# A change to a kernel

A Trainium2 kernel in raw Bass. Each change is traced through the code before it is run; then its result is given, and at the end why.

## The kernel

This version passes the check below. Parts that the changes do not touch are left out, as marked.

~~~python
import numpy as np
import concourse.bass as bass
from concourse import mybir
from contextlib import ExitStack
F32, I32, F16, BF16 = mybir.dt.float32, mybir.dt.int32, mybir.dt.float16, mybir.dt.bfloat16
ALU, ACT = mybir.AluOpType, mybir.ActivationFunctionType
def gnn_kernel(nc, x, src, dst, edge_attr, W, b, w1, b1, w2, b2, wg, bg, wu, bu, out):
    P = 128
    N, D = x.shape
    E = src.shape[0]
    DE = edge_attr.shape[1]
    K = P - 2
    GT = 4
    T_REAL = -(-E // K)
    T = -(-T_REAL // (2 * GT)) * 2 * GT
    G = T // GT
    STEPS = G // 2
    R = 5
    RSTEPS = G // R
    assert RSTEPS * R == G
    SLOTS = T * P
    LAST_ROWS = E - (T_REAL - 1) * K
    NODE_GROUP = GT * P
    NG = -(-N // NODE_GROUP)
    NG_LAST_P = (N - (NG - 1) * NODE_GROUP) // GT
    PAIRS = NG // 2
    assert NG % 2 == 0 and 2 * STEPS == PAIRS + 1 and (N - (NG - 1) * NODE_GROUP) % GT == 0
    HI = -(-N // P)
# ... lines 29 to 32 left out
    EPS = 1e-5
# ... lines 34 to 40 left out
    x1_tab = dram("x1_tab", (SLOTS + N, D), F32)
    def slots_of(tab, g):
        return tab[bass.ds(g * (GT * P), GT * P), :].rearrange("(t s) d -> s t d", s=P)
    def nodes_of(tab, g, base=0, parts=P):
        return tab[bass.ds(g * NODE_GROUP + base, parts * GT), :].rearrange("(p j) d -> p (j d)", j=GT)
    ctx = ExitStack()
    with ctx:
        def sb(name, shape, dt=F32):
            return ctx.enter_context(nc.sbuf_tensor(name, shape, dt))
        def sem(name):
            return ctx.enter_context(nc.semaphore(name))
        bank = [ctx.enter_context(nc.psum_tensor(f"bank{i}", [P, 512], F32)) for i in range(8)]
        ident = sb("ident", [P, P])
        before = sb("before", [P, P])
# ... lines 55 to 58 left out
        iota_h = sb("iota_h", [P, HI], F16)
# ... lines 60 to 65 left out
        w2sb, wux, wua = sb("w2sb", [P, D]), sb("wux", [P, D]), sb("wua", [P, D])
# ... lines 67 to 71 left out
        plain_h = sb("plain_h", [P, D])
# ... lines 73 to 77 left out
        rows = sb("rows", [P, 6, 2, P])
# ... lines 79 to 94 left out
        hi_i, hi_f, lo_f = sb("hi_i", [P, T], I32), sb("hi_f", [P, T]), sb("lo_f", [P, T])
        hot_lo, hot_hi = sb("hot_lo", [P, 2, GT, P], F16), sb("hot_hi", [P, 2, GT, HI], F16)
# ... lines 97 to 100 left out
        part = sb("part", [P, 2, T])
# ... lines 102 to 104 left out
        s_consts, s_mask0, s_load, s_idx_ld, s_chain = (sem(n) for n in ("s_consts", "s_mask0", "s_load", "s_idx_ld", "s_chain"))
        s_prefill, s_pe0, s_act0 = (sem(n) for n in ("s_prefill", "s_pe0", "s_act0"))
        s_wt = sem("s_wt")
        s_keys, s_tab = sem("s_keys"), sem("s_tab")
        s_hot, s_hot_used = sem("s_hot"), sem("s_hot_used")
        s_pool_turn = sem("s_pool_turn")
        s_act_turn = sem("s_act_turn")
        mark = {}
        room = sb("room", [P, 38 * GT * D])
        taken = [0, 0]
        def view(area, slots, *shape):
            lo = taken[area]
            taken[area] += slots
            assert taken[area] <= 38
            v_ = room[:, lo * GT * D:(lo + slots) * GT * D]
            if shape[0] == "rows":
                return v_.rearrange("p (u e) -> p u e", u=slots)
            if shape[0] == "tiles":
                return v_.rearrange("p (t d) -> p t d", d=D)
            return v_.rearrange("p (u t d) -> p u t d", u=slots, t=GT)
        xs, axs = view(0, 2, "groups"), view(0, 2, "groups")
        tabs = sb("tabs", [P, 2, GT, 2])
        ids_h, ids_a, ids_c = (sb(f"ids_{n}", [P, 2, GT], I32) for n in "hac")
# ... lines 128 to 142 stand in the diff
        sA_xs, sA_tab = ([sem(f"a_{n}{u}") for u in range(2)] for n in ("xs", "tab"))
        s_carry0, s_carry1, s_cst0, s_cst1, s_cpe0, s_cpe1 = (sem(n) for n in ("s_carry0", "s_carry1", "s_cst0", "s_cst1", "s_cpe0", "s_cpe1"))
# ... lines 145 to 152 stand in the diff
        turned = sb("turned", [P, 4, GT * P])
        csT, cdT, ceT = turned[:, 0:2, :], turned[:, 2:4, :], sb("ceT", [DE, 2, GT * P])
        per = 2 * GT * P
# ... lines 156 to 158 left out
        sC = {n: sem("c_" + n) for n in ("ids", "cfl", "T", "sT", "dT", "eT", "H", "h", "G", "g", "M", "m", "part", "partev")}
        sC_xs, sC_xd, sC_ea, sC_st = ([sem(f"c_{n}{u}") for u in range(2)] for n in ("xs", "xd", "ea", "st"))
        dms, dkey, dS, dxd, daT, dh, dz, dout = bxs, bkey, bS, bxd, baT, bh, bz, bx1
        dxT = turned[:, 0:3, :]
        sD = {n: sem("d_" + n) for n in ("ids", "S", "A", "Aev", "T", "Tev", "O", "h", "z", "out")}
        sD_ms, sD_key, sD_xd, sD_st = ([sem(f"d_{n}{u}") for u in range(R)] for n in ("ms", "key", "xd", "st"))
        block = ctx.enter_context(nc.Block())
        def steps(eng, body, count=STEPS):
            body(0)
# ... lines 168 to 175 stand in the diff
        def back3(u):
            return next(d for d in range(1, R + 1) if AT[(u - d) % R] == AT[u])
        class Chain:
            def __init__(self, eng, semaphore, share=0):
# ... lines 180 to 200 stand in the diff
            link = prep.link
            nc.vector.memset(dst_i[:, :, :], int(NO_KEY))
            nc.vector.memset(src_i[:, :, :], 0)
# ... lines 204 to 211 left out
            link(nc.vector.memset(rows[:, :, :, :], 0.0))
# ... lines 213 to 280 left out
            nc.vector.tensor_scalar(idx_out[:, :], cols[:, QB, :], SKIP, None, ALU.add)
            inv_sqrt(prep, rdst[:, :], tmp_c[:, :], half_c[:, :], scr_c[:, :])
            link(nc.vector.tensor_tensor(rdst[:, :], rdst[:, :], valid[:, :], ALU.mult))
# ... lines 284 to 286 left out
            nc.vector.tensor_scalar(bias3[:, :, :], bias_part[:, :, :], third_m[:, 0:1], None, ALU.mult)
            link(nc.vector.tensor_tensor(bias_rest[:, :, :], bias_in[:, :, :], bias_part[:, :, :], ALU.subtract))
            for n in (1, 2):
                link(nc.vector.tensor_copy(bias_part[:, :, :], bias_rest[:, :, :]))
                for w in range(4):
                    nc.vector.scalar_tensor_tensor(bias3[:, w, :], bias_part[:, w, :], third_m[:, n:n + 1], bias3[:, w, :], ALU.mult, ALU.add)
                link(nc.vector.tensor_tensor(bias_rest[:, :, :], bias_rest[:, :, :], bias_part[:, :, :], ALU.subtract))
            v.wait_ge(s_wt, 1)
# ... lines 295 to 310 stand in the diff
                return ins
            def normalize(nm, at, dest, z, n):
                for t in range(n):
# ... lines 314 to 365 stand in the diff
            nc.vector.tensor_scalar(tab[:, 4, :], tab[:, 0, :], 1.0, None, ALU.max)
            link(nc.vector.tensor_scalar(tab[:, 7, :], node_i[:, :], float(SLOTS), None, ALU.add))
            inv_sqrt(prep, tab[:, 5, :], tab[:, 4, :], tab[:, 8, :], tab[:, 6, :])
            v.wait_ge(s_pe0, 5)
            link(nc.vector.tensor_copy(tab[:, 1, :], bank[6][:, 0:HI]))
            link(nc.vector.tensor_tensor_scan(tab[:, 2, :], ones[:, 0:HI], tab[:, 1, :], 0.0, ALU.mult, ALU.add))
            link(nc.vector.tensor_tensor(tab[:, 3, :], tab[:, 2, :], tab[:, 1, :], ALU.subtract))
            link(nc.vector.tensor_tensor(tab[:, 3, :], tab[:, 3, :], bank[5][:, 0:HI], ALU.add))
            link(nc.vector.tensor_scalar(tab_i[:, :], tab[:, 3, :], 0.5 - K / 2, 1.0 / K, ALU.add, ALU.mult))
            link(nc.vector.tensor_copy(tab[:, 6, :], tab_i[:, :]))
            link(nc.vector.scalar_tensor_tensor(tab[:, 3, :], tab[:, 6, :], float(P - K), tab[:, 3, :], ALU.mult, ALU.add))
            link(nc.vector.tensor_tensor(tab[:, 6, :], tab[:, 3, :], tab[:, 7, :], ALU.subtract))
            link(nc.vector.scalar_tensor_tensor(tab[:, 6, :], tab[:, 0, :], 0.0, tab[:, 6, :], ALU.is_gt, ALU.mult))
            link(nc.vector.tensor_tensor(tab[:, 6, :], tab[:, 6, :], tab[:, 7, :], ALU.add))
# ... lines 380 to 383 left out
            for w in range(2):
                nc.vector.tensor_copy(tab_out[:, 0:full, :, w], bank[4 + w][:, 0:full * P].rearrange("p (c l) -> p c l", c=full))
# ... lines 386 to 395 stand in the diff
                    if not first(s):
                        v.wait_ge(sA["part"], g - 1)
                    nc.vector.tensor_copy(idx_x1[:, bass.ds(g * GT, GT)], tabs[:, u, :, 1])
                    chain.link(nc.vector.tensor_tensor(weight0[0:K, bass.ds(g * GT, GT)], tabs[0:K, u, :, 0],
                                                       rdst[0:K, bass.ds(g * GT, GT)], ALU.mult))
                    nc.vector.tensor_tensor(flw[:, u, :, :], firstlast[:, bass.ds(g * GT, GT), :],
# ... lines 402 to 408 stand in the diff
                nc.vector.tensor_tensor(chain_a[:, 0, 1:T], lk, wh[:, 0:T - 1], ALU.mult)
                nc.vector.tensor_tensor(chain_b[:, 0, 1:T], lk, part[:, 1, 0:T - 1], ALU.mult)
                nc.vector.tensor_tensor(chain_a[:, 1, 0:T - 1], lk, wh[:, 1:T], ALU.mult)
                link(nc.vector.tensor_tensor(chain_b[:, 1, 0:T - 1], lk, part[:, 0, 1:T], ALU.mult))
                nc.vector.tensor_tensor_scan(carry[:, 0, 1:T], chain_a[:, 0, 1:T], chain_b[:, 0, 1:T], 0.0, ALU.mult, ALU.add)
                link(nc.vector.tensor_tensor_scan(carry[:, 1, 0:T - 1][:, ::-1], chain_a[:, 1, 0:T - 1][:, ::-1],
                                                  chain_b[:, 1, 0:T - 1][:, ::-1], 0.0, ALU.mult, ALU.add))
                v.sem_inc(s_cpe, 1)
                v.wait_ge(s_cpe, 2)
                nc.vector.tensor_copy(carry_rows[:, :, :, :].rearrange("p a c d -> p (a c d)"), bank[6][:, :]).then_inc(s_carry, 1)
            carries(sA["partev"], s_cpe0, s_carry0)
            def select(S, keys, weights, s, u, s_key, s_used, s_out):
# ... lines 421 to 423 left out
                for t in range(GT):
                    at = g * GT + t
# ... lines 426 to 428 left out
            def edge_layer(keys, S, weights, xd, h, z, dest, sem_of, s_key, s_xd, xd_count, s_st, st_count, s_done):
                def residual(s, u):
# ... lines 431 to 434 left out
                    nc.vector.tensor_tensor(z[:, u, :, :], xd[:, u, :, :], h[:, u, :, :], ALU.add).then_inc(sem_of["z"], 1)
# ... lines 436 to 438 left out
                def step(s, ahead=True):
# ... lines 440 to 448 left out
                    if behind:
                        chain.link(statistics(s - 1, R - 1))
                        sums(norm_e, 0, R * GT)
                        for u in range(R):
                            if not (isinstance(s, int) and s == 1):
                                v.wait_ge(s_st[u], st_count * (s - 1))
                            normalize(norm_e, u * GT, dest[:, u, :, :], z[:, u, :, :], GT).then_inc(s_done, 1)
# ... lines 456 to 461 left out
            chain = Chain(v, sem("s_chain_b"), share=16)
            edge_layer(bkey, bS, weight0, bxd, bh, bz, bx1, sB, sB_key, sB_xd, 64, sB_st, 16, sB["x1"])
            def product_c(g, u, n):
# ... lines 465 to 468 left out
                nc.vector.scalar_tensor_tensor(cm[:, u, :, :].rearrange("p t d -> p (t d)"), cg[:, u, :, :].rearrange("p t d -> p (t d)"),
                                               1.0, bank[5][:, :], ALU.add, ALU.mult).then_inc(sC["m"], 1)
            def step_c(s):
                for u in range(2):
                    g = s * 2 + u
                    if not first(s):
                        v.wait_ge(sC["part"], g - 1)
                    nc.vector.tensor_tensor(cfl[:, u, :, :], firstlast[:, bass.ds(g * GT, GT), :],
                                            weight1[:, bass.ds(g * GT, GT)].unsqueeze(2).to_broadcast([P, GT, 2]),
                                            ALU.mult).then_inc(sC["cfl"], 1)
                    v.wait_ge(sC["T"], g + 1)
                    if not first(s):
                        v.wait_ge(sC["G"], g - 1)
# ... lines 482 to 490 left out
            product_c(G - 1, 1, STEPS - 1)
            carries(sC["partev"], s_cpe1, s_carry1)
            chain = Chain(v, sem("s_chain_d"), share=16)
            edge_layer(dkey, dS, weight1, dxd, dh, dz, dout, sD, sD_key, sD_xd, 16, sD_st, 64, sD["out"])
        @block.scalar
        def _(act):
            def turn():
                act.sem_inc(s_act_turn, 1)
            act.wait_ge(s_load, 16 * 15)
            nc.scalar.activation(plain_h[:, :], bias_in[:, B_B, :], ACT.Tanh).then_inc(s_act0, 1)
            def keep_part(g, u, s_part, s_partev, b0):
                act.wait_ge(s_part, g + 1)
# ... lines 503 to 529 stand in the diff
                nc.scalar.activation(bh[:, u, :, :].rearrange("p t d -> p (t d)"), bank[3 + AT[u]][:, :], ACT.Tanh).then_inc(sB["h"], 1)
            def step_b(s):
                for u in range(R):
                    g = s * R + u
                    act.wait_ge(sB["A"], g + 1)
                    free(act, sB["O"], g, back3(u))
                    nc.scalar.activation(baT[:, AT[u], :], bank[AT[u]][:, :], ACT.Copy).then_inc(sB["Aev"], 1)
                    if not (first(s) and u == 0):
# ... lines 538 to 540 left out
            with act.Fori(2, RSTEPS) as s:
                step_b(s)
            tanh_b(G - 1, R - 1)
            def gates_c(g, u):
# ... lines 545 to 548 left out
                nc.scalar.activation(chT[:, u, :], bank[3][:, :], ACT.Silu, bias=b1c[:, 0:1]).then_inc(sC["h"], 1)
                act.wait_ge(sC["G"], g + 1)
                if not early:
                    act.wait_ge(sC["m"], g - 1)
                nc.scalar.activation(cg[:, u, :, :].rearrange("p t d -> p (t d)"), bank[4][:, :], ACT.Tanh, scale=0.5).then_inc(sC["g"], 1)
            def step_c(s):
                for u in range(2):
                    g = s * 2 + u
                    act.wait_ge(sC["T"], g + 1)
                    if not first(s):
                        act.wait_ge(sC["G"], g - 1)
                    nc.scalar.activation(csT[:, u, :], bank[0][:, :], ACT.Copy).then_inc(sC["sT"], 1)
                    nc.scalar.activation(ceT[:, u, :], bank[2][0:DE, :], ACT.Copy).then_inc(sC["eT"], 1)
# ... lines 562 to 572 left out
            def silu_d(g, u):
                act.wait_ge(sD["O"], g + 1)
                free(act, sD["z"], g, R)
                nc.scalar.activation(dh[:, u, :, :].rearrange("p t d -> p (t d)"), bank[6 + u % 2][:, :], ACT.Silu).then_inc(sD["h"], 1)
            def step_d(s):
                for u in range(R):
# ... lines 579 to 581 left out
                    nc.scalar.activation(dxT[:, AT[u], :], bank[3 + AT[u]][:, :], ACT.Copy).then_inc(sD["Tev"], 1)
                    act.wait_ge(sD["A"], g + 1)
                    nc.scalar.activation(daT[:, AT[u], :], bank[AT[u]][:, :], ACT.Copy).then_inc(sD["Aev"], 1)
# ... lines 585 to 592 left out
        def _(pe):
            mm = nc.tensor.matmul
            def transpose(dest, src_, parts=P):
                return nc.tensor.transpose(dest, src_, ident[0:parts, 0:parts])
# ... lines 597 to 600 left out
            for c in range(2):
                for n, col in enumerate((scan_lo[:, c, K - 1:K], scan_hi[:, c, 0:1], tile_flags[:, c, 0:1], tile_flags[:, c, 1:2])):
                    at = (n % 2) * 2 * P + c * P
# ... lines 604 to 609 left out
            mm(bank[3][:, :], ones[0:1, 0:P], line[0:1, 2:4, :].rearrange("o a b -> o (a b)"), start=True, stop=True).then_inc(s_pe0, 1)
            pe.wait_ge(s_chain, mark["rows"])
            for n in range(6):
                transpose(bank[n][:, 0:P], rows[:, n, 0, :])
                ins = transpose(bank[n][:, P:T], rows[0:T - P, n, 1, :], T - P)
            ins.then_inc(s_pe0, 1)
            mm(bank[7][:, 0:HI], zerosb[:, 0:P], zerosb[:, 0:HI], start=True, stop=False)
            pe.wait_ge(s_chain, mark["weights"])
            def bias_mm(dest, n):
# ... lines 619 to 648 stand in the diff
            mm(bank[6][:, 0:HI], ones[:, 0:P], tab[:, 0, :], start=True, stop=True).then_inc(s_pe0, 1)
            pe.wait_ge(s_chain, mark["tab"])
            for c in range(HC):
                n = min(P, HI - c * P)
                for w, q in enumerate((5, 6)):
# ... lines 654 to 662 stand in the diff
                    pe.wait_ge(sA["flw"], g + 1)
                    if not first(s):
                        pe.wait_ge(sA["partev"], g - 1)
# ... lines 666 to 672 stand in the diff
                    for c in range(2):
                        ins = transpose(bank[6][:, (2 * a + c) * P:(2 * a + c + 1) * P], carry[:, a, c * P:(c + 1) * P])
                ins.then_inc(s_cpe, 1)
            carry_mm(s_cpe0)
            def out_b(g, u):
# ... lines 678 to 681 left out
                for t in range(GT):
                    ins = mm(o[:, tile_at(t)], baT[:, AT[u], tile_at(t)], WT[:, :], start=False, stop=t == GT - 1)
                ins.then_inc(sB["O"], 1)
# ... lines 685 to 700 left out
            pe.wait_ge(sB["h"], G)
# ... lines 702 to 718 left out
            def messages_c(g, u):
# ... lines 720 to 726 left out
                mm(bank[3][:, :], w1e[:, :], ceT[:, u, :], start=False, stop=True).then_inc(sC["H"], 1)
# ... lines 728 to 734 left out
                ins.then_inc(sC["G"], 1)
# ... lines 736 to 742 left out
            def part_c(g, u):
                pe.wait_ge(sC["m"], g + 1)
                pe.wait_ge(sC["cfl"], g + 1)
                if not (isinstance(g, int) and g < 2):
                    pe.wait_ge(sC["partev"], g - 1)
                for t in range(GT):
                    ins = mm(bank[6 + u][:, 2 * t:2 * t + 2], cm[:, u, t, :], cfl[:, u, t, :], start=t == 0, stop=t == GT - 1)
                ins.then_inc(sC["part"], 1)
# ... lines 751 to 766 left out
            pe.wait_ge(sC["partev"], G)
            carry_mm(s_cpe1)
            def out_d(g, u):
                pe.wait_ge(sD["Tev"], g + 1)
# ... lines 771 to 777 left out
                ins.then_inc(sD["O"], 1)
# ... lines 779 to 800 left out
        def _(sp):
# ... lines 802 to 808 left out
            with nc.allow_non_contiguous_dma(reason="one key per tile"):
                pairs = ((prev_i[1:P, 0:1], K - 1, P - 1), (prev_i[0:C1_TILES, 1:2], P * K - 1, C1_TILES),
                         (next_i[:, 0:1], K, P), (next_i[0:C1_TILES - 1, 1:2], (P + 1) * K, C1_TILES - 1))
                for tile, at, n in pairs:
                    sp.dma_start(tile, dst[at:at + (n - 1) * K + 1].unsqueeze(1)[::K, :]).then_inc(s_idx_ld, 16)
            for tile, ap in ((Wsb[:, :], W), (w1s[:, :], w1[0:D, :]), (w1d[:, :], w1[D:2 * D, :]), (w1e[:, :], w1[2 * D:, :]),
                             (wgs[:, :], wg[0:D, :]), (wgd[:, :], wg[D:2 * D, :]), (wge[:, :], wg[2 * D:, :]),
                             (w2sb[:, :], w2), (wux[:, :], wu[0:D, :]), (wua[:, :], wu[D:, :]),
                             (b1c[:, :], b1.unsqueeze(1))):
                sp.dma_start(tile, ap).then_inc(s_load, 16)
            for n, ap in ((B_B, b), (B_B2, b2), (B_BG, bg), (B_BU, bu)):
                sp.dma_start(bias_in[:, n, :], ap.unsqueeze(0).to_broadcast([P, D])).then_inc(s_load, 16)
# ... lines 821 to 855 stand in the diff
                         tab_out[:, 0:full, :, :].rearrange("p c l w -> p c (l w)")).then_inc(s_tab, 16)
            sp.dma_start(node_tab[full * P * P:HI * P, :].rearrange("(p l) w -> p (l w)", l=P),
                         tab_out[0:HI - full * P, full, :, :].rearrange("p l w -> p (l w)")).then_inc(s_tab, 16)
            for u in range(2):
                sp.wait_ge(sH_st[u], 16 * STEPS)
            def load_a(s, u):
# ... lines 862 to 881 stand in the diff
                    sp.dma_start(src_feat.rearrange("(t s) d -> t s d", s=P)[c * P:c * P + n, K + side, :],
                                 carry_rows[0:n, side, c, :]).then_inc(s_cst0, 16)
            sp.wait_ge(s_cst0, 64)
            sp.wait_ge(s_keys, 32)
            def load_b(s, u):
                g = s * R + u
                free(sp, sB["S"], g, R)
                sp.dma_start(bkey[:, u, :], key_rows[bass.ds(g * GT, GT), :].rearrange("t s -> (t s)").unsqueeze(0)
                             .to_broadcast([P, GT * P])).then_inc(sB_key[u], 16)
                free(sp, sB["A"], g, R)
                sp.dma_start(bxs[:, u, :, :], slots_of(src_feat, g)).then_inc(sB_xs[u], 16)
            def store_b(s, u):
                g = s * R + u
                sp.wait_ge(sB["x1"], g + 1)
                sp.dma_start(slots_of(x1_tab, g), bx1[:, u, :, :]).then_inc(sB_st[u], 16)
# ... lines 897 to 910 left out
            def load_c(s, u):
# ... lines 912 to 914 left out
                sp.dma_start(cxd[:, u, :, :], slots_of(x1_tab, g)).then_inc(sC_xd[u], 16)
                at = g * (GT * K)
                if isinstance(g, int) and g == G - 1:
                    full = T_REAL - 1 - g * GT
                    sp.dma_start(cea[0:K, u, 0:full, :],
                                 edge_attr[at:at + full * K, :].rearrange("(t i) d -> i t d", i=K)).then_inc(sC_ea[u], 16)
                    sp.dma_start(cea[0:LAST_ROWS, u, full, :], edge_attr[at + full * K:E, :]).then_inc(sC_ea[u], 16)
                else:
                    sp.dma_start(cea[0:K, u, :, :],
                                 edge_attr[bass.ds(at, GT * K), :].rearrange("(t i) d -> i t d", i=K)).then_inc(sC_ea[u], 16)
# ... lines 925 to 941 left out
            for u in range(2):
                sp.wait_ge(sC_st[u], 16 * STEPS)
# ... lines 944 to 949 left out
            def load_d(s, u):
                g = s * R + u
                free(sp, sD["S"], g, R)
                sp.dma_start(dkey[:, u, :], key_rows[bass.ds(g * GT, GT), :].rearrange("t s -> (t s)").unsqueeze(0)
                             .to_broadcast([P, GT * P])).then_inc(sD_key[u], 16)
                free(sp, sD["A"], g, R)
                sp.dma_start(dms[:, u, :, :], slots_of(messages, g)).then_inc(sD_ms[u], 16)
            def load_residual_d(s, u):
                g = s * R + u
                free(sp, sD["z"], g, R)
                sp.dma_start(dxd[:, u, :, :], slots_of(x1_tab, g)).then_inc(sD_xd[u], 16)
# ... lines 961 to 974 left out
        def _(pool):
# ... lines 976 to 984 left out
            nc.gpsimd.affine_select(out=before[:, :], in_=ones[:, 0:P], pattern=[[1, P]], compare_op=ALU.is_gt,
                                    fill=0.0, base=0, channel_multiplier=-1).then_inc(s_consts, 1)
            def turn():
                pool.sem_inc(s_pool_turn, 1)
            def take_ids(ids, idx, s, u, s_ids, n=2):
                g = s * n + u
                nc.gpsimd.tensor_copy(ids[:, u, :], idx[:, bass.ds(g * GT, GT)]).then_inc(s_ids, 1)
                pool.wait_ge(s_ids, g + 1)
                turn()
            def gather(dest, table, ids, u, t, s_done):
                nc.gpsimd.indirect_dma_start(dest, None, table, bass.IndirectOffsetOnAxis(ap=ids[:, u, t:t + 1], axis=0)
                                             ).then_inc(s_done, 16)
            pool.wait_ge(s_chain, mark["deg"])
            def step_h(s):
                for u in range(2):
                    if not first(s):
                        pool.wait_ge(sH_st[u], 16 * s)
                        turn()
                    take_ids(ids_h, idx_src, s, u, s_hids)
                    for t in range(GT):
                        gather(xs[:, u, t, :], x[:, :], ids_h, u, t, sH_xs[u])
            steps(pool, step_h)
            pool.wait_ge(s_tab, 32)
            def step_a(s):
                for u in range(2):
                    if not first(s):
                        pool.wait_ge(sA["flw"], s * 2 + u - 1)
                        turn()
                    take_ids(ids_a, idx_src, s, u, sA["ids"])
                    for t in range(GT):
                        gather(tabs[:, u, t, :], node_tab[:, :], ids_a, u, t, sA_tab[u])
            steps(pool, step_a)
            def step_b(s):
                for u in range(R):
                    if not first(s):
                        pool.wait_ge(sB["z"], s * R + u - R + 1)
                        turn()
                    take_ids(ids_b, idx_dst, s, u, sB["ids"], R)
                    for t in range(GT):
                        gather(bxd[:, u, t, :], x[:, :], ids_b, u, t, sB_xd[u])
# ... lines 1025 to 1031 stand in the diff
                        pool.wait_ge(sC["T"], s * 2 + u - 1)
                        turn()
                    take_ids(ids_c, idx_x1, s, u, sC["ids"])
# ... lines 1035 to 1041 stand in the diff
                        pool.wait_ge(sD_st[u], 64 * s)
                        turn()
                    take_ids(ids_d, idx_out, s, u, sD["ids"], R)
                    pool.wait_ge(sD["out"], s * R + u + 1)
                    turn()
                    for t in range(GT):
                        nc.gpsimd.indirect_dma_start(out[:, :], bass.IndirectOffsetOnAxis(ap=ids_d[:, u, t:t + 1], axis=0),
                                                     dout[:, u, t, :], None, bounds_check=N - 1, oob_is_err=False
                                                     ).then_inc(sD_st[u], 16)
            steps(pool, step_d, RSTEPS)
# ... lines 1052 to 1067 left out
~~~

## The check

Each version is built for the chip and then run in the instruction-level simulator with its race detector on. The run must end, and the outputs must be finite and agree with the reference within bounds. A version can fail by a data race, a semaphore race, a deadlock, NaN or inf, wrong values, a read of memory that it has not written, or a refusal by the build. The simulator fills memory that was never written with NaN and refuses most reads of bytes that still belong to an earlier tile. The race detector takes semaphore waits and drains, with what follows from them, as order. Queue order serves between TensorE's matmuls and transposes, except in the row-tile case below; on another engine it does not order a compute instruction's write after an earlier compute instruction's read, whatever the distance. It also counts as data races, when nothing orders them, two engines on one PSUM bank and 32-partition quadrant, reads included; two matmuls from different row tiles of one tiling mode into one bank and quadrant; and two Pool instructions in which different Q7 cores both read or both write the same 16 partitions, the cores being counted from each operand's start partition. A wait on an engine's compute instruction covers its earlier compute instructions. Most reads of SBUF or PSUM bytes last written under another tensor's name are refused, padding included.

## Change 1, to the kernel above

~~~diff
--- before.py
+++ after.py
@@ -128,15 +128,17 @@
         ids_b, ids_d = (sb(f"ids_{n}", [P, R, GT], I32) for n in "bd")
         flw = sb("flw", [P, 2, GT, 2])
         PT = 2 * GT
-        nx, nz, nx1, nh, nout = (view(0, 2, "tiles") for _ in range(5))
-        nx1T = view(0, 2, "rows")
+        nx, nz, nx1, nh, nz2, nout = ([view(0, 2, "tiles") for _ in range(2)] for _ in range(6))
+        nx1T = [view(0, 2, "rows") for _ in range(2)]
         class Norm:
             def __init__(self, name, n):
                 self.st = sb(name + "_st", [P, n, 6])
                 self.tmp = sb(name + "_tmp", [P, 4, n])
                 self.mean, self.var, self.mhalf, self.rstd = (sb(name + t, [P, n]) for t in ("_mean", "_var", "_mhalf", "_rstd"))
+        shift_n = sb("shift_n", [P, 2 * PT])
         norm_n, norm_e = Norm("norm_n", 2 * PT), Norm("norm_e", R * GT)
-        sN = {n: sem("n_" + n) for n in ("nx", "z1", "x1", "T", "Tev", "O", "h", "z2", "out", "x1st", "outst")}
+        sN = {n: sem("n_" + n) for n in ("z1", "norm", "x1", "T", "Tev", "O", "h", "z2", "out")}
+        sN_x, sN_x1st, sN_outst = ([sem(f"n_{n}_{q}") for q in range(2)] for n in ("x", "x1st", "outst"))
         sH_xs, sH_st = ([sem(f"h_{n}{u}") for u in range(2)] for n in ("xs", "st"))
         s_hids = sem("h_ids")
         sA = {n: sem("a_" + n) for n in ("ids", "flw", "part", "partev")}
@@ -145,8 +147,8 @@
         AT = (0, 1, 0, 1, 2)
         bx1, bz, bh = view(1, R, "groups"), view(1, R, "groups"), view(1, R, "groups")
         baT = view(1, 3, "rows")
-        bS, bxs, bxd = view(1, R, "groups"), view(1, R, "groups"), view(1, R, "groups")
-        bkey = view(1, R, "rows")
+        bS, bxs = view(1, R, "groups"), view(1, R, "groups")
+        bkey, bxd = view(1, R, "rows"), view(1, R, "groups")
         sB = {n: sem("b_" + n) for n in ("ids", "S", "A", "Aev", "O", "h", "z", "x1")}
         sB_xs, sB_key, sB_xd, sB_st = ([sem(f"b_{n}{u}") for u in range(R)] for n in ("xs", "key", "xd", "st"))
         cxs, cxd, cea = sb("cxs", [P, 2, GT, D]), sb("cxd", [P, 2, GT, D]), sb("cea", [P, 2, GT, DE])
@@ -168,8 +170,28 @@
             with eng.Fori(1, count - 1) as s:
                 body(s)
             body(count - 1)
+        assert STEPS % 2 == 1 and PAIRS == 2 * STEPS - 1
+        HALF = STEPS // 2
+        def steps_h(eng, body):
+            body(0, 0, 0)
+            body(1, 0, 1)
+            body(2, 1, 0)
+            with eng.Fori(1, HALF) as i:
+                body(i * 2 + 1, i, 1)
+                body(i * 2 + 2, i + 1, 0)
+        def steps_a(eng, body):
+            body(0, HALF, 1)
+            body(1, HALF + 1, 0)
+            body(2, HALF + 1, 1)
+            with eng.Fori(1, HALF - 1) as i:
+                body(i * 2 + 1, i + HALF + 1, 0)
+                body(i * 2 + 2, i + HALF + 1, 1)
+            body(STEPS - 2, 2 * HALF, 0)
+            body(STEPS - 1, 2 * HALF, 1)
         def first(s):
             return isinstance(s, int) and s == 0
+        def before_pair(k, n):
+            return isinstance(k, int) and k < n
         def free(eng, semaphore, g, back):
             if not (isinstance(g, int) and g < back):
                 eng.wait_ge(semaphore, g - back + 1)
@@ -180,21 +202,23 @@
                 self.eng, self.semaphore, self.share, self.base, self.used = eng, semaphore, share, 0, 0
             def begin(self, s):
                 self.base, self.used = s * self.share, 0
-            def link(self, ins):
+            def link(self, ins, beside=None, n=0):
                 self.used += 1
                 ins.then_inc(self.semaphore, 1)
+                if beside is not None:
+                    beside(n)
                 self.eng.wait_ge(self.semaphore, self.base + self.used)
             def end(self):
                 assert self.used <= self.share, self.used
                 if self.used < self.share:
                     self.eng.sem_inc(self.semaphore, self.share - self.used)
-        def inv_sqrt(chain, y, v_, mhalf, tmp):
+        def inv_sqrt(chain, y, v_, mhalf, tmp, beside=None, n=0):
             nc.vector.tensor_scalar(mhalf, v_, -0.5, None, ALU.mult)
-            chain.link(nc.vector.tensor_scalar(y.bitcast(I32), v_.bitcast(I32), -0.5, float(0x5F3759DF), ALU.mult, ALU.add))
-            for _ in range(3):
-                chain.link(nc.vector.tensor_tensor(tmp, y, y, ALU.mult))
-                chain.link(nc.vector.tensor_tensor(tmp, tmp, mhalf, ALU.mult))
-                chain.link(nc.vector.scalar_tensor_tensor(y, tmp, 1.5, y, ALU.add, ALU.mult))
+            chain.link(nc.vector.tensor_scalar(y.bitcast(I32), v_.bitcast(I32), -0.5, float(0x5F3759DF), ALU.mult, ALU.add), beside, n)
+            for i in range(3):
+                chain.link(nc.vector.tensor_tensor(tmp, y, y, ALU.mult), beside, n + 3 * i + 1)
+                chain.link(nc.vector.tensor_tensor(tmp, tmp, mhalf, ALU.mult), beside, n + 3 * i + 2)
+                chain.link(nc.vector.scalar_tensor_tensor(y, tmp, 1.5, y, ALU.add, ALU.mult), beside, n + 3 * i + 3)
         @block.vector
         def _(v):
             prep = Chain(v, s_chain)
@@ -295,16 +319,16 @@
             link(nc.vector.tensor_copy(WT[:, :], bank[6][:, 0:P]))
             mark["weights"] = prep.used
             v.wait_ge(s_act0, 1)
-            def sums(nm, lo, hi):
+            def sums(nm, lo, hi, beside=lambda i: None):
                 tmp, st = nm.tmp, nm.st
                 nc.vector.tensor_tensor(tmp[:, 0, lo:hi], st[:, lo:hi, 1], st[:, lo:hi, 4], ALU.add)
                 nc.vector.tensor_tensor(tmp[:, 1, lo:hi], st[:, lo:hi, 1], st[:, lo:hi, 4], ALU.subtract)
-                chain.link(nc.vector.tensor_tensor(tmp[:, 2, lo:hi], st[:, lo:hi, 2], st[:, lo:hi, 5], ALU.add))
+                chain.link(nc.vector.tensor_tensor(tmp[:, 2, lo:hi], st[:, lo:hi, 2], st[:, lo:hi, 5], ALU.add), beside, 0)
                 nc.vector.tensor_scalar(nm.mean[:, lo:hi], tmp[:, 0, lo:hi], 0.5, None, ALU.mult)
-                chain.link(nc.vector.scalar_tensor_tensor(tmp[:, 3, lo:hi], tmp[:, 1, lo:hi], D / 4.0, tmp[:, 1, lo:hi], ALU.mult, ALU.mult))
-                chain.link(nc.vector.tensor_tensor(tmp[:, 3, lo:hi], tmp[:, 3, lo:hi], tmp[:, 2, lo:hi], ALU.add))
-                chain.link(nc.vector.tensor_scalar(nm.var[:, lo:hi], tmp[:, 3, lo:hi], 1.0 / D, EPS, ALU.mult, ALU.add))
-                inv_sqrt(chain, nm.rstd[:, lo:hi], nm.var[:, lo:hi], nm.mhalf[:, lo:hi], tmp[:, 0, lo:hi])
+                chain.link(nc.vector.scalar_tensor_tensor(tmp[:, 3, lo:hi], tmp[:, 1, lo:hi], D / 4.0, tmp[:, 1, lo:hi], ALU.mult, ALU.mult), beside, 1)
+                chain.link(nc.vector.tensor_tensor(tmp[:, 3, lo:hi], tmp[:, 3, lo:hi], tmp[:, 2, lo:hi], ALU.add), beside, 2)
+                chain.link(nc.vector.tensor_scalar(nm.var[:, lo:hi], tmp[:, 3, lo:hi], 1.0 / D, EPS, ALU.mult, ALU.add), beside, 3)
+                inv_sqrt(chain, nm.rstd[:, lo:hi], nm.var[:, lo:hi], nm.mhalf[:, lo:hi], tmp[:, 0, lo:hi], beside, 4)
             def stats(nm, at, z, n):
                 for t in range(n):
                     ins = nc.vector.bn_stats(nm.st[:, at + t, :], z[:, t, :])
@@ -314,52 +338,53 @@
                     ins = nc.vector.tensor_scalar(dest[:, t, :], z[:, t, :], nm.mean[:, at + t:at + t + 1],
                                                   nm.rstd[:, at + t:at + t + 1], ALU.subtract, ALU.mult)
                 return ins
-            def nodes(k, k_first=False, k_last=False):
-                here, there = not k_last, not k_first
+            def nodes(j, q, here=True, beside=lambda i: None):
+                k = j * 2 + q
+                there = not before_pair(k, 2)
                 if here:
-                    v.wait_ge(sN["nx"], 32 * (k + 1))
+                    v.wait_ge(sN_x[q], 32 * (j + 1))
                     if there:
-                        v.wait_ge(sN["x1"], k)
-                    chain.link(nc.vector.tensor_tensor(nz[:, :, :], nx[:, :, :],
-                                                       plain_h[:, :].unsqueeze(1).to_broadcast([P, PT, D]), ALU.add))
-                    v.sem_inc(sN["z1"], 1)
-                    last = stats(norm_n, 0, nz, PT)
+                        v.wait_ge(sN["x1"], k - 1)
+                    nc.vector.tensor_tensor(nz[q], nx[q], plain_h[:, :].unsqueeze(1).to_broadcast([P, PT, D]),
+                                            ALU.add).then_inc(sN["z1"], 1)
                 if there:
-                    v.wait_ge(sN["h"], 2 * k)
-                    if not (isinstance(k, int) and k == 1):
-                        v.wait_ge(sN["out"], k - 1)
-                    chain.link(nc.vector.tensor_tensor(nh[:, :, :], nx1[:, :, :], nh[:, :, :], ALU.add))
-                    last = stats(norm_n, PT, nh, PT)
+                    v.wait_ge(sN["h"], 2 * (k - 1))
+                    if not before_pair(k, 4):
+                        v.wait_ge(sN["out"], k - 3)
+                    nc.vector.tensor_tensor(nz2[q], nx1[q], nh[q], ALU.add).then_inc(sN["z2"], 1)
+                if here:
+                    v.wait_ge(sN["z1"], k + 1)
+                    last = stats(norm_n, 0, nz[q], PT)
+                if there:
+                    v.wait_ge(sN["z2"], k - 1)
+                    last = stats(norm_n, PT, nz2[q], PT)
                 chain.link(last)
-                sums(norm_n, 0 if here else PT, 2 * PT if there else PT)
-                if here:
-                    if there:
-                        v.wait_ge(sN["x1st"], 32 * k)
-                    normalize(norm_n, 0, nx1, nz, PT).then_inc(sN["x1"], 1)
-                if there:
-                    if not (isinstance(k, int) and k == 1):
-                        v.wait_ge(sN["outst"], 32 * (k - 1))
-                    normalize(norm_n, PT, nout, nh, PT).then_inc(sN["out"], 1)
-            def hot(s, u):
+                lo, hi = 0 if here else PT, 2 * PT if there else PT
+                if not before_pair(k, 1):
+                    v.wait_ge(sN["x1"], k if here else PAIRS)
+                if not before_pair(k, 3):
+                    v.wait_ge(sN["out"], k - 2)
+                sums(norm_n, lo, hi, beside)
+                nc.vector.scalar_tensor_tensor(shift_n[:, lo:hi], norm_n.mean[:, lo:hi], -1.0, norm_n.rstd[:, lo:hi],
+                                               ALU.mult, ALU.mult).then_inc(sN["norm"], 1)
+            def hot(s, u, t):
                 g = s * 2 + u
-                if not first(s):
+                if t == 0 and not first(s):
                     v.wait_ge(s_hot_used, g - 1)
-                for t in range(GT):
-                    at = g * GT + t
-                    nc.vector.tensor_scalar(hot_lo[:, u, t, :], iota_h[:, 0:P], lo_f[:, bass.ds(at, 1)], None, ALU.is_equal)
-                    ins = nc.vector.tensor_scalar(hot_hi[:, u, t, :], iota_h[:, :], hi_f[:, bass.ds(at, 1)], None, ALU.is_equal)
-                ins.then_inc(s_hot, 1)
-            chain = Chain(v, sem("s_chain_h"), share=18)
-            def step_h(s):
+                at = g * GT + t
+                nc.vector.tensor_scalar(hot_lo[:, u, t, :], iota_h[:, 0:P], lo_f[:, bass.ds(at, 1)], None, ALU.is_equal)
+                ins = nc.vector.tensor_scalar(hot_hi[:, u, t, :], iota_h[:, :], hi_f[:, bass.ds(at, 1)], None, ALU.is_equal)
+                if t == GT - 1:
+                    ins.then_inc(s_hot, 1)
+            chain = Chain(v, sem("s_chain_h"), share=16)
+            def step_h(s, j, q):
+                def beside(i):
+                    if 1 <= i <= 2 * GT:
+                        hot(s, (i - 1) // GT, (i - 1) % GT)
                 chain.begin(s)
-                hot(s, 0)
-                hot(s, 1)
-                nodes(s, first(s))
+                nodes(j, q, True, beside)
                 chain.end()
-            step_h(0)
-            step_h(1)
-            with v.Fori(2, STEPS) as s:
-                step_h(s)
+            steps_h(v, step_h)
             v.wait_ge(s_pe0, 4)
             link(nc.vector.tensor_copy(tab[:, 0, :], bank[7][:, 0:HI]))
             mark["counts"] = prep.used
@@ -386,10 +411,10 @@
                 ins = nc.vector.tensor_copy(tab_out[0:rest, full, :, w], bank[4 + w][0:rest, full * P:HC * P])
             link(ins)
             mark["tabout"] = prep.used
-            chain = Chain(v, sem("s_chain_a"), share=20)
-            def step_a(s):
+            chain = Chain(v, sem("s_chain_a"), share=18)
+            def step_a(s, j, q):
                 chain.begin(s)
-                nodes(s + STEPS, False, isinstance(s, int) and s == STEPS - 1)
+                nodes(j, q, not (isinstance(s, int) and s == STEPS - 1))
                 for u in range(2):
                     g = s * 2 + u
                     v.wait_ge(sA_tab[u], 64 * (s + 1))
@@ -402,7 +427,9 @@
                                             weight0[:, bass.ds(g * GT, GT)].unsqueeze(2).to_broadcast([P, GT, 2]),
                                             ALU.mult).then_inc(sA["flw"], 1)
                 chain.end()
-            steps(v, step_a)
+            steps_a(v, step_a)
+            chain.begin(STEPS)
+            nodes(STEPS, 0, False)
             def carries(s_partev, s_cpe, s_carry):
                 v.wait_ge(s_partev, G)
                 lk, wh = linked[:, 1:T], whole
@@ -503,27 +530,47 @@
                 turn()
                 nc.scalar.activation(part[:, :, bass.ds(g * GT, GT)].rearrange("p a t -> p t a"),
                                      bank[b0 + u][:, 0:2 * GT].rearrange("p (t a) -> p t a", a=2), ACT.Copy).then_inc(s_partev, 1)
-            def nodes(k, k_first=False):
-                for w in range(2):
-                    act.wait_ge(sN["T"], 2 * k + w + 1)
-                    if not k_first:
-                        act.wait_ge(sN["O"], 2 * k + w - 1)
-                    nc.scalar.activation(nx1T[:, w, :], bank[w][:, :], ACT.Copy).then_inc(sN["Tev"], 1)
-                for w in range(2):
-                    if w == 0 and not k_first:
-                        act.wait_ge(sN["out"], k)
-                    act.wait_ge(sN["O"], 2 * k + w + 1)
-                    nc.scalar.activation(nh[:, w * GT:(w + 1) * GT, :].rearrange("p t d -> p (t d)"), bank[2 + w][:, :],
-                                         ACT.Silu).then_inc(sN["h"], 1)
-            nodes(0, True)
-            with act.Fori(1, STEPS) as k:
-                nodes(k)
-            def step_a(s):
-                if not (isinstance(s, int) and s == STEPS - 1):
-                    nodes(s + STEPS)
+            def nodes(j, q, here=True):
+                k = j * 2 + q
+                act.wait_ge(sN["norm"], k + 1)
+                if here:
+                    if not before_pair(k, 2):
+                        act.wait_ge(sN_x1st[q], 32 * j)
+                    turn()
+                    for t in range(PT):
+                        ins = nc.scalar.activation(nx1[q][:, t, :], nz[q][:, t, :], ACT.Identity, bias=shift_n[:, t:t + 1],
+                                                   scale=norm_n.rstd[:, t:t + 1])
+                    ins.then_inc(sN["x1"], 1)
+                if not before_pair(k, 2):
+                    if not before_pair(k, 4):
+                        act.wait_ge(sN_outst[q], 32 * (j - 1))
+                    turn()
+                    for t in range(PT):
+                        ins = nc.scalar.activation(nout[q][:, t, :], nz2[q][:, t, :], ACT.Identity,
+                                                   bias=shift_n[:, PT + t:PT + t + 1], scale=norm_n.rstd[:, PT + t:PT + t + 1])
+                    ins.then_inc(sN["out"], 1)
+                if here:
+                    for w in range(2):
+                        act.wait_ge(sN["T"], 2 * k + w + 1)
+                        if not before_pair(k, 2):
+                            act.wait_ge(sN["O"], 2 * k + w - 3)
+                        nc.scalar.activation(nx1T[q][:, w, :], bank[w][:, :], ACT.Copy).then_inc(sN["Tev"], 1)
+                    if not before_pair(k, 2):
+                        act.wait_ge(sN["z2"], k - 1)
+                    for w in range(2):
+                        act.wait_ge(sN["O"], 2 * k + w + 1)
+                        nc.scalar.activation(nh[q][:, w * GT:(w + 1) * GT, :].rearrange("p t d -> p (t d)"), bank[2 + w][:, :],
+                                             ACT.Silu).then_inc(sN["h"], 1)
+            steps_h(act, lambda s, j, q: nodes(j, q))
+            def step_a(s, j, q):
                 for u in range(2):
-                    keep_part(s * 2 + u, u, sA["part"], sA["partev"], 4)
-            steps(act, step_a)
+                    if not first(s):
+                        keep_part(s * 2 - 2 + u, u, sA["part"], sA["partev"], 4)
+                nodes(j, q, not (isinstance(s, int) and s == STEPS - 1))
+            steps_a(act, step_a)
+            for u in range(2):
+                keep_part(G - 2 + u, u, sA["part"], sA["partev"], 4)
+            nodes(STEPS, 0, False)
             def tanh_b(g, u):
                 act.wait_ge(sB["O"], g + 1)
                 free(act, sB["z"], g, R)
@@ -619,30 +666,31 @@
                 return mm(dest, onesb[:, :], bias3[:, n, :].unsqueeze(1).to_broadcast([P, GT, D]), start=True, stop=False)
             def tile_at(t):
                 return slice(t * P, (t + 1) * P)
-            def nodes(k, k_first=False):
+            def nodes(j, q):
+                k = j * 2 + q
                 pe.wait_ge(sN["x1"], k + 1)
                 for w in range(2):
-                    if not k_first:
+                    if not before_pair(k, 1):
                         pe.wait_ge(sN["Tev"], 2 * k + w - 1)
                     for t in range(GT):
-                        ins = transpose(bank[w][:, tile_at(t)], nx1[:, w * GT + t, :])
+                        ins = transpose(bank[w][:, tile_at(t)], nx1[q][:, w * GT + t, :])
                     ins.then_inc(sN["T"], 1)
                 for w in range(2):
                     pe.wait_ge(sN["Tev"], 2 * k + w + 1)
-                    if not k_first:
+                    if not before_pair(k, 1):
                         pe.wait_ge(sN["h"], 2 * k + w - 1)
                     bias_mm(bank[2 + w][:, :], B_BU)
                     for t in range(GT):
-                        ins = mm(bank[2 + w][:, tile_at(t)], nx1T[:, w, tile_at(t)], wux[:, :], start=False, stop=t == GT - 1)
+                        ins = mm(bank[2 + w][:, tile_at(t)], nx1T[q][:, w, tile_at(t)], wux[:, :], start=False, stop=t == GT - 1)
                     ins.then_inc(sN["O"], 1)
-            def step_h(s):
+            def step_h(s, j, q):
+                nodes(j, q)
                 for u in range(2):
                     pe.wait_ge(s_hot, s * 2 + u + 1)
                     for t in range(GT):
                         ins = mm(bank[7][:, 0:HI], hot_lo[0:K, u, t, :], hot_hi[0:K, u, t, :], start=False, stop=False)
                     ins.then_inc(s_hot_used, 1)
-                nodes(s, first(s))
-            steps(pe, step_h)
+            steps_h(pe, step_h)
             mm(bank[7][:, 0:HI], zerosb[:, 0:P], zerosb[:, 0:HI], start=False, stop=True).then_inc(s_pe0, 1)
             pe.wait_ge(s_chain, mark["counts"])
             mm(bank[5][:, 0:HI], before[:, :], tab[:, 0, :], start=True, stop=True)
@@ -654,9 +702,9 @@
                     ins = transpose(bank[4 + w][0:n, c * P:(c + 1) * P], tab[:, q, c * P:c * P + n])
             ins.then_inc(s_pe0, 1)
             pe.wait_ge(s_chain, mark["tabout"])
-            def step_a(s):
+            def step_a(s, j, q):
                 if not (isinstance(s, int) and s == STEPS - 1):
-                    nodes(s + STEPS)
+                    nodes(j, q)
                 for u in range(2):
                     g = s * 2 + u
                     pe.wait_ge(sA_xs[u], 16 * (s + 1))
@@ -666,7 +714,7 @@
                     for t in range(GT):
                         ins = mm(bank[4 + u][:, 2 * t:2 * t + 2], axs[:, u, t, :], flw[:, u, t, :], start=t == 0, stop=t == GT - 1)
                     ins.then_inc(sA["part"], 1)
-            steps(pe, step_a)
+            steps_a(pe, step_a)
             def carry_mm(s_cpe):
                 pe.wait_ge(s_cpe, 1)
                 for a in range(2):
@@ -821,35 +869,37 @@
             sp.wait_ge(s_chain, mark["keys"])
             sp.dma_start(key_rows[0:P, :], rows[:, QK, 0, :]).then_inc(s_keys, 16)
             sp.dma_start(key_rows[P:T, :], rows[0:T - P, QK, 1, :]).then_inc(s_keys, 16)
-            def load_nodes(k):
+            def load_nodes(j, q):
                 for w in range(2):
-                    g = k * 2 + w
+                    g = (j * 2 + q) * 2 + w
                     parts = NG_LAST_P if isinstance(g, int) and g == NG - 1 else P
-                    sp.dma_start(nx[0:parts, w * GT:(w + 1) * GT, :].rearrange("p j d -> p (j d)"),
-                                 nodes_of(x, g, 0, parts)).then_inc(sN["nx"], 16)
-            def store_nodes(k, tile, table, base, s_done):
+                    sp.dma_start(nx[q][0:parts, w * GT:(w + 1) * GT, :].rearrange("p j d -> p (j d)"),
+                                 nodes_of(x, g, 0, parts)).then_inc(sN_x[q], 16)
+            def store_nodes(j, q, tile, table, base, s_done):
                 for w in range(2):
-                    g = k * 2 + w
+                    g = (j * 2 + q) * 2 + w
                     parts = NG_LAST_P if isinstance(g, int) and g == NG - 1 else P
                     sp.dma_start(nodes_of(table, g, base, parts),
                                  tile[0:parts, w * GT:(w + 1) * GT, :].rearrange("p j d -> p (j d)")).then_inc(s_done, 16)
-            def nodes(k, k_first=False, k_last=False, k_next=True):
-                if k_next:
+            def nodes(j, q, here=True, ahead=True):
+                k = j * 2 + q
+                if ahead:
                     sp.wait_ge(sN["z1"], k + 1)
-                    load_nodes(k + 1)
-                if not k_last:
+                    load_nodes(j + 1, q)
+                if here:
                     sp.wait_ge(sN["x1"], k + 1)
-                    store_nodes(k, nx1, x1_tab, SLOTS, sN["x1st"])
-                if not k_first:
-                    sp.wait_ge(sN["out"], k)
-                    store_nodes(k - 1, nout, out, 0, sN["outst"])
-            load_nodes(0)
-            def step_h(s):
+                    store_nodes(j, q, nx1[q], x1_tab, SLOTS, sN_x1st[q])
+                if not before_pair(k, 2):
+                    sp.wait_ge(sN["out"], k - 1)
+                    store_nodes(j - 1, q, nout[q], out, 0, sN_outst[q])
+            load_nodes(0, 0)
+            load_nodes(0, 1)
+            def step_h(s, j, q):
                 for u in range(2):
                     sp.wait_ge(sH_xs[u], 64 * (s + 1))
                     sp.dma_start(slots_of(src_feat, s * 2 + u), xs[:, u, :, :]).then_inc(sH_st[u], 16)
-                nodes(s, first(s))
-            steps(sp, step_h)
+                nodes(j, q)
+            steps_h(sp, step_h)
             sp.wait_ge(s_chain, mark["tabout"])
             full = HC - 1
             sp.dma_start(node_tab[0:full * P * P, :].rearrange("(c p l) w -> p c (l w)", p=P, l=P),
@@ -862,20 +912,24 @@
                 if not first(s):
                     sp.wait_ge(sA["part"], s * 2 + u - 1)
                 sp.dma_start(axs[:, u, :, :], slots_of(src_feat, s * 2 + u)).then_inc(sA_xs[u], 16)
-            def step_a(s):
-                k = s + STEPS
+            def step_a(s, j, q):
                 end = isinstance(s, int)
-                nodes(k, False, end and k == PAIRS, not (end and k >= PAIRS - 1))
                 if not (end and s == STEPS - 1):
                     for u in range(2):
                         load_a(s + 1, u)
+                nodes(j, q, not (end and s == STEPS - 1), not (end and s >= STEPS - 3))
             for u in range(2):
                 load_a(0, u)
-            step_a(0)
-            with sp.Fori(1, STEPS - 3) as s:
-                step_a(s)
-            for s in range(STEPS - 3, STEPS):
-                step_a(s)
+            body = step_a
+            body(0, HALF, 1)
+            body(1, HALF + 1, 0)
+            body(2, HALF + 1, 1)
+            with sp.Fori(1, HALF - 2) as i:
+                body(i * 2 + 1, i + HALF + 1, 0)
+                body(i * 2 + 2, i + HALF + 1, 1)
+            for s in range(STEPS - 4, STEPS):
+                body(s, (s + STEPS) // 2, (s + STEPS) % 2)
+            nodes(STEPS, 0, False, False)
             sp.wait_ge(s_carry0, 1)
             for side in range(2):
                 for c, n in ((0, P), (1, T - P)):
@@ -1025,7 +1079,8 @@
             steps(pool, step_b, RSTEPS)
             for u in range(R):
                 pool.wait_ge(sB_st[u], 16 * RSTEPS)
-            pool.wait_ge(sN["x1st"], 32 * PAIRS)
+            for q in range(2):
+                pool.wait_ge(sN_x1st[q], 32 * (STEPS - q))
             def step_c(s):
                 for u in range(2):
                     if not first(s):
@@ -1035,7 +1090,8 @@
                     for t in range(GT):
                         gather(cxs[:, u, t, :], x1_tab[:, :], ids_c, u, t, sC_xs[u])
             steps(pool, step_c)
-            pool.wait_ge(sN["outst"], 32 * PAIRS)
+            for q in range(2):
+                pool.wait_ge(sN_outst[q], 32 * (STEPS - q))
             def step_d(s):
                 for u in range(R):
                     if not first(s):
~~~

### Trace

1. The diff, hunk by hunk.
- Views: `nx, nz, nx1, nh, nz2, nout` become lists of two 2-slot views, `nx1T` likewise; `shift_n` is new. `sN_x`, `sN_x1st`, `sN_outst` are now per q; `norm`, `z2` are counted.
- `bkey` and `bxd` swap places in area 1.
- `steps_h`, `steps_a`, `before_pair` are added; `link` and `inv_sqrt` take `beside`.
- DVE: `sums`, `nodes` and `hot` are rewritten; shares become 16 and 18; `nodes(STEPS, 0, False)` is added.
- ACT: normalising moves here; `keep_part` lags one step. PE: `nodes` goes before the hot matmuls.
- SP: stores and loads by q; `load_a` before `nodes`. Pool: final waits by q.

2. Sizes. T lies between P and 2P, G = T/4 must divide by 5 and be even, so T is 160, 200 or 240 and STEPS 20, 25 or 30. The new assert needs an odd STEPS, which 25 meets (N near 50000, PAIRS = 49, HALF = 12). The shape itself is not printed, though the old assert with NG even admits this case. `PAIRS == 2 * STEPS - 1` restates the old assert.

3. Loop coverage. `steps_h`: s = 0, 1, 2, then i = 1..11 gives 3..24, with k = 2j+q = s. `steps_a`: s = 0 has k = 25, s = 1 has 26, s = 2 has 27; i = 1..10 gives s = 3..22 with k = 28..47; then k = 48 and k = 49 (here False). The extra call has k = 50. SP: i = 1..9 gives s = 3..20, then 21..24 as ints. Pair 48 is loaded at k = 46, s = 21, an int, so g = 97 gets `NG_LAST_P`. `ahead` is off from s = 22, so pair 49 is never loaded. Its x1 store is at s = 23, its out store in `nodes(STEPS, 0, False, False)`; both int.

4. Space. Area 0: xs 0-2, axs 2-4, nx 4-8, nz 8-12, nx1 12-16, nh 16-20, nz2 20-24, nout 24-28, nx1T 28-32; at most 38. Area 1: bx1 0-5, bz 5-10, bh 10-15, baT 15-18, bS 18-23, bxs 23-28, bkey 28-33, bxd 33-38. `shift_n` adds 64 bytes.

5. Does Pool's early gather into bxd hit node buffers? Its first `step_b` has no wait on the node phase, but bxd starts at slot 33 and area 0 ends at 32. The swap closes it; the old place would have hit nx1T.

6. DVE trips. k = 0: waits `sN_x[0]` >= 32, writes nz[0], z1 = 1, stats after z1 >= 1. k = 2: waits x1 >= 1 (ACT has read nz[0] of pair 0), h >= 2, writes nz2[0], z2 = 1 = k-1. k = 4: out >= 1, the out made at step 2, which read nz2[0]. At k = 3, symbolic, the wait is out >= 0: harmless, since nz2[1] has its first write. k = 50: h >= 98 (pair 48), out >= 47. bn_stats waits on z1 and z2, then `chain.link(last)` covers the reads.

7. Can rstd or `shift_n` be overwritten while step k-1's ACT still reads them? x1 >= k and out >= k-2 are the final counts of ACT step k-1; for k = 49 and 50 x1 is 49 = PAIRS, and out >= 47 and 48. These waits also follow `norm`, so the unlinked DVE read of mean and rstd by the shift instruction is ordered too. The shift reads rstd after the last link's wait.

8. Link counts: 1 for `last`, 4 in `sums`, 10 in `inv_sqrt`: 15 <= 16. Phase a adds two: 17 <= 18. The extra call begins at 25*18, where step 24 ended. `beside` indices run 0..13; 1..8 give (u,t) each once, and `s_hot` is raised at t = 3.

9. ACT. nx1[q] at step k: `norm` >= k+1 follows DVE's z2 read of nx1[q]; T was awaited at k-2, covering PE's transposes; `sN_x1st[q]` >= 32j is the store of pair k-2. nout[q]: `sN_outst[q]` >= 32(j-1); at k = 50 that is 768 = 24 stores, pairs 0..46. nx1T[q]: O >= 2k+w-3 is pair k-2. nh[q]: z2 >= k-1 is this step's read. Bias and scale are fp32 [P,1] SBUF operands, which ScalarE takes; scale*z - mean*rstd is the same value as before up to rounding.

10. PE. bank[w] is rewritten after Tev >= 2k+w-1, bank[2+w] after h >= 2k+w-1; k = 0 alone skips them. nx1T is read after Tev >= 2k+w+1. No bank meets two engines.

11. Does the hot loop cycle? DVE step s waits `s_hot_used` >= 2s-1, raised by PE in step s-1 after `nodes(s-1)`, which needs x1 >= s, that is norm of DVE step s-1, already given. ACT's z2 and store waits in that step are also met by then. No cycle.

12. Phase a. PE step s needs partev >= 2s-1 and 2s, raised at the start of ACT step s, before its `nodes`. That needs part from PE step s-1 and flw from DVE step s-1. SP's `load_a(s + 1, u)` waits part >= 2s+1+u from PE step s before SP `nodes(k)`. PE step s needs only SP's work of step s-2 (load of pair k, x1 store k-2, out store k-4) and the `load_a` of s-1. At the end parts 48 and 49 are kept before `nodes(50)`, and DVE reaches `nodes(50)` before `carries`. No deadlock.

13. Semaphore reuse: load (j+1,q) is issued after z1 >= k+1, which follows DVE's wait on `sN_x[q]`. A store for q follows an x1 or out that waited for the preceding one. Each wait names a full count.

14. Is the final store from nout[0] (slots 24-26) still reading when `load_b` writes bxs (23-28)? SP waits neither `sN_outst` nor `sN_x1st`. Between them stand the carry_rows stores on the same queue and `sp.wait_ge(s_cst0, 64)`. The Trainium skill's DMA page says that the increment is a strongly ordered write behind every earlier write of that SDMA engine; a 128-partition store uses all 16 engines. That page also warns against taking completion as FIFO where a later DMA uses fewer engines, and the 128-row stores do not. The old kernel leaned on the same order: nx1 and nout lay under bz and bh, and no unprinted line can have waited on `x1st` or `outst`, since those keys are now gone. So it closes on this order, the thinnest of all.

15. The area 1 writes of bS and bkey, over nh, nz2 and nx1T, follow SP's out >= 49, which follows DVE's norm at k = 50, its h >= 98 and thus PE's last O.

16. Pool: `32 * (STEPS - q)` gives 25 and 24 stores, the even and odd pairs. Pad rows of the last nx[0] half hold pair 46 data, written.

17. Weighing: the riskiest access is bxs over nout[0], closed by `sp.wait_ge(s_cst0, 64)` behind full-width stores. Within the node phase every new buffer has an exact count. The forecast is a pass.

Verdict before the run: it passes the check (chance of passing: 84 in 100).

### Result

The version passed the check.

## Why change 1 passed

A near version failed with a data race:

~~~text
RaceCondition: Single-core race (core 0)
WRITE(room) without proper synchronization with prior op READ(room) which is PE instruction #1296, but this WRITE is only synchronized with PE instructions through #1286. The current op is SDMA packets on SWDGE queue 0 (qPoolDynamic) engines 0,1,2,3,4,5,6,7,8,9,10,11,12,13,14,15 (#400 on engine 0).
Prior Instruction I-4380 :  PE Matmult out=[dt.float32@bank2_set:[[512, 128], [1, 128]]] in=[dt.float32@wux_set:[[128, 128], [1, 128]], dt.float32@room_set+14336:[[19456, 128], [1, 128]]] start_tensor_calc=False stop_tensor_calc=False tile_size=(128, 128) tile_position=(0, 0) 
[cut]
~~~

From that version to this one:

~~~diff
--- before.py
+++ after.py
@@ -148,6 +148,6 @@
         bx1, bz, bh = view(1, R, "groups"), view(1, R, "groups"), view(1, R, "groups")
         baT = view(1, 3, "rows")
-        bS, bxs, bxd = view(1, R, "groups"), view(1, R, "groups"), view(1, R, "groups")
-        bkey = view(1, R, "rows")
+        bS, bxs = view(1, R, "groups"), view(1, R, "groups")
+        bkey, bxd = view(1, R, "rows"), view(1, R, "groups")
         sB = {n: sem("b_" + n) for n in ("ids", "S", "A", "Aev", "O", "h", "z", "x1")}
         sB_xs, sB_key, sB_xd, sB_st = ([sem(f"b_{n}{u}") for u in range(R)] for n in ("xs", "key", "xd", "st"))
~~~

The place most likely to break is Pool's first gather in `step_b`. It writes `bxd` as soon as Pool leaves `step_a`, and its printed waits there reach only the `flw` instructions, not the node phase that still runs beside it.

Area 0 now fills slots 0 to 32, with `nx1T` last: `nx1T[0]` in 28-30 and `nx1T[1]` in 30-32. The line `bkey, bxd = view(1, R, "rows"), view(1, R, "groups")` puts `bxd` in slots 33-38, clear of every node buffer.

The near version had `bxd` in 28-33, by the removed lines of the diff. Its message fits: the matmul reads `room_set+14336`, and 14336 / 512 = 28, the first tile of `nx1T[0]`. The output in `bank2` and the operand `wux` match `mm(bank[2 + w][:, tile_at(t)], nx1T[q][:, w, tile_at(t)], wux[:, :], ...)` at w = 0. The writer is a DMA on `qPoolDynamic`, ordered after PE only through #1286, while the read is #1296. That this DMA is the `bxd` gather is likely; the message names only `room`.

`bkey` can lie over `nx1T`, since SP loads it only after `sp.wait_ge(sN["out"], k - 1)` at k = 50. That wait follows h >= 98 and so PE's last read. In the kernel before, area 0 ended at slot 16, so `bxd` at 28-33 met nothing. The deciding rule, that a write overlapping another engine's earlier read needs a wait that covers that read, comes from the check and the message.

On a chip. No chip run of this version is shown, and a pass in the simulator leaves that open.

The trace in hindsight. The forecast was right. Step 5 decided it: area 0 ends at slot 32, `bxd` starts at 33, and "the old place would have hit nx1T" is what the near run reports. Step 4's slot table, recounted, holds, as do the 15 and 17 links, the 768 at k = 50 and the waits of 47, 48 and 98. 

Step 2 takes T = 200 and PAIRS = 49 from divisibility and the odd-STEPS assert; N and E are not printed. The pass settles step 14's doubt for the checker only: `bxs` over `nout` is accepted behind `sp.wait_ge(s_cst0, 64)`. Step 17 ranks that access as riskiest, yet the near run failed on the one closed in step 5.

To carry over. When enlarged buffers share one arena with a later phase, recount the slots of both areas and check first the later buffer whose writer waits least on the earlier phase, here Pool's gather into `bxd`.
